# A change to a kernel

A Trainium2 kernel in raw Bass. Each change is traced through the code before it is run; then its result is given, and at the end why.

## The inputs

From the reference program:

~~~python
kernel_name = 'mk_sandwich_d1_jaxref_r8_4e29d8'
~~~

The reference program's inputs, by name, type and shape:

~~~text
L0_attn_x: float32 [16, 512, 128]
L0_attn_ln_w: float32 [4, 128]
L0_attn_ln_b: float32 [4, 128]
L0_attn_log_dt: float32 [4, 128]
L0_attn_A_re_log: float32 [4, 128, 32]
L0_attn_A_im: float32 [4, 128, 32]
L0_attn_C_re: float32 [4, 128, 32]
L0_attn_C_im: float32 [4, 128, 32]
L0_attn_D_skip: float32 [4, 128]
L0_attn_W_out: float32 [4, 256, 128]
L0_attn_b_out: float32 [4, 256]
L0_ffn_w1: float32 [8, 512, 128]
L0_ffn_w2: float32 [8, 128, 256]
L0_ffn_router_w: float32 [8, 128]
~~~

## The kernel

This version passes the check below. Parts that the changes do not touch are left out, as marked.

~~~python
import concourse.bass as bass
from concourse import mybir
from contextlib import ExitStack
P = 128
NL, H, N = 4, 128, 32
B, L = 16, 512
J = L // P
TILES = J * B
CHUNK = 16
# ... lines 10 to 15 stand in the diff
SLOTS = 4
KPAD = 128
KROW = KPAD + L
# ... lines 19 to 24 stand in the diff
AX = mybir.AxisListType
TWO_PI = 6.283185307179586
TWO_PI_HI = 6.28125
TWO_PI_LO = TWO_PI - TWO_PI_HI
Z_SCALE = 1024.0
K_SCALE = 8192.0
ROUND = 12582912.0
PI = 3.1415925
class Steps:
    def __init__(self, eng, sem, base=0):
        self.eng, self.sem, self.base, self.n = eng, sem, base, 0
    def done(self, ins):
        ins.then_inc(self.sem, 1)
# ... lines 38 to 45 stand in the diff
            return ctx.enter_context(nc.sbuf_tensor(name, shape, F32))
        def sem(name):
            return ctx.enter_context(nc.semaphore(name))
        bank = [ctx.enter_context(nc.psum_tensor(f"bank{i}", [P, 512], F32)) for i in range(8)]
        hres = sb("hres", [P, TILES, H])
        zbuf = sb("zbuf", [P, TILES * H])
        ybuf = sb("ybuf", [P, TILES, H])
# ... lines 53 to 55 left out
        z_tok = zbuf[:, :].rearrange("p (t h) -> p t h", h=H)
        toep_flat = toep[:, :, :, :].rearrange("p s g l -> p (s g l)")
        ln_tmp = sb("ln_tmp", [P, CHUNK, H])
        stats = sb("stats", [P, CHUNK, 6])
        mean = sb("mean", [P, CHUNK])
# ... lines 61 to 63 left out
        rstd = sb("rstd", [P, CHUNK])
# ... lines 65 to 67 left out
        ident = sb("ident", [P, P])
# ... lines 69 to 90 left out
        iota = sb("iota", [P, NB + NA])
# ... lines 92 to 95 left out
        ybuf_flat = ybuf[:, :, :].rearrange("p t h -> p (t h)")
# ... lines 97 to 99 left out
        q_cnt = big(toep_flat, 6 * H * NA, NB)
        p_ang = big(toep_flat, 0, NA)
        p_cnt = big(toep_flat, H * NA, NA)
        p_mag = big(toep_flat, 2 * H * NA, NA)
        p_sin = big(toep_flat, 3 * H * NA, NA)
        p_t1 = big(toep_flat, 4 * H * NA, NA)
        p_t2 = big(toep_flat, 5 * H * NA, NA)
# ... lines 107 to 119 stand in the diff
        s_act, s_wo, s_bo, s_bh = sem("act_steps"), sem("wo_ready"), sem("bo_ready"), sem("bo_halved")
        s_exp1, s_small, s_pmag, s_pcyc = sem("exp_small"), sem("small_ready"), sem("p_mag_in"), sem("p_cycles")
        s_e2 = sem("act_small_done")
        s_qmag_in, s_pmag_done, s_qmag_done = sem("q_mag_in"), sem("p_mag_done"), sem("q_mag_done")
        s_qk, s_qcyc, s_ptrig, s_qtrig = sem("q_count_used"), sem("q_cycles"), sem("p_trig"), sem("q_trig")
        s_cp, s_qready, s_dpad = sem("cp_ready"), sem("q_ready"), sem("dpad_ready")
        s_blk, s_kps, s_ksb = sem("blk_staged"), sem("kernel_psum"), sem("kernel_evacuated")
        s_blk0 = sem("blk_zeroed")
        s_same0, s_same, s_bound_in, s_bound, s_pw, s_pwT, s_unscale = (
            sem("same_layer_zeroed"), sem("same_layer_ready"), sem("bound_terms"), sem("bound_psum"),
            sem("unscale_rows"), sem("unscale_psum"), sem("unscale_ready"))
        s_norm_in, s_norm, s_wmul, s_zf, s_z1 = (sem("norm_in"), sem("normalized"), sem("weighted"),
                                                 sem("z_float"), sem("z_high"))
        s_ones = sem("ones_ready")
        s_brow = sem("b_rows_loaded")
        s_lnw_cur = sem("lnw_cur_ready")
        s_lnw, s_k1 = sem("ln_weights_scaled"), sem("kernel_high")
        s_kd, s_kz = sem("kernels_stored"), sem("pad_stored")
        s_var, s_rstd = sem("ln_var"), sem("ln_rstd")
        s_toep = [sem(f"toep_loaded{s}") for s in range(SLOTS)]
        s_z, s_conv, s_y = sem("z_ready"), sem("conv_done"), sem("y_ready")
# ... lines 141 to 150 stand in the diff
        def _(sp):
            sp.dma_start(par[:, 0, :], a_re_log).then_inc(s_par, 16)
            for layer in range(NL):
                sp.dma_start(par[layer * N:(layer + 1) * N, 1, :],
                             bass.AP(log_dt.tensor, layer * H, [[0, N], [1, H]])).then_inc(s_par, 16)
            for k, row_of in ((5, ln_w), (6, ln_b), (7, d_skip)):
                for layer in range(NL):
                    sp.dma_start(par[layer * N:(layer + 1) * N, k, :],
                                 bass.AP(row_of.tensor, layer * H, [[0, N], [1, H]])).then_inc(s_scale, 16)
# ... lines 160 to 162 left out
            sp.dma_start(hres[:, :, :], x).then_inc(s_x, 16)
            sp.dma_start(lnw[:, 0:NL, :], bass.AP(ln_w.tensor, 0, [[0, P], [H, NL], [1, H]])).then_inc(s_wts, 16)
            sp.dma_start(lnb[:, 0:NL, :], bass.AP(ln_b.tensor, 0, [[0, P], [H, NL], [1, H]])).then_inc(s_wts, 16)
            sp.dma_start(wo[:, :, :], w_out).then_inc(s_wts, 16)
            sp.dma_start(bo[:, :, :], b_out).then_inc(s_wts, 16)
            sp.dma_start(router_sb[:, :], router).then_inc(s_wts, 16)
# ... lines 169 to 174 stand in the diff
                sp.dma_start(kd[layer, :, KPAD:KROW, :].rearrange("h (a b) k -> a h (b k)", b=NB),
                             k_sb[layer * NA:(layer + 1) * NA].rearrange("p h b k -> p h (b k)")).then_inc(s_kd, 16)
            sp.wait_ge(s_kd, 16 * NL)
            sp.wait_ge(s_kz, 16)
            with sp.Fori(0, NL) as layer:
                with sp.Fori(0, GROUPS // SLOTS) as g:
                    for s in range(SLOTS):
                        sp.wait_ge(s_conv, layer * GROUPS + g * SLOTS + s + 1)
                        first = KPAD - (P - 1)
                        src = bass.AP(kd, layer * (H * KROW * 2) + g * (SLOTS * GROUP * KROW * 2)
                                      + (s * GROUP * KROW + first) * 2, [[2, P], [KROW * 2, GROUP], [1, 2 * L]])
# ... lines 186 to 199 stand in the diff
            nc.gpsimd.memset(ln_tmp[:, 0:4, :], 0.0).then_inc(s_const, 1)
# ... lines 201 to 208 stand in the diff
            nc.gpsimd.memset(neg_half[:, :], -0.5).then_inc(s_sel, 1)
            nc.gpsimd.memset(half_pi[:, :], TWO_PI / 4).then_inc(s_iota, 1)
            nc.gpsimd.memset(lnw[:, NL, :], Z_SCALE).then_inc(s_sel, 1)
# ... lines 212 to 219 left out
            nc.gpsimd.affine_select(out=ident[:, :], in_=ident[:, :], compare_op=ALU.not_equal, fill=1.0,
                                    base=0, pattern=[[-1, P]], channel_multiplier=1).then_inc(s_sel, 1)
            nc.gpsimd.affine_select(out=d_sel[:, :, 0:1], in_=d_sel[:, :, 0:1], compare_op=ALU.not_equal, fill=1.0,
                                    base=0, pattern=[[-N, NL], [0, 1]], channel_multiplier=1).then_inc(s_sel, 1)
# ... lines 224 to 231 left out
            def root(i):
                pool.wait_ge(s_var, i + 1)
                nc.gpsimd.tensor_tensor(rstd[:, :], var[:, :], neg_half[:, :], ALU.pow).then_inc(s_rstd, 1)
            def weigh(i, w):
                pool.wait_ge(s_norm, (i + 1) * CHUNK)
                nc.gpsimd.tensor_tensor(ln_tmp[:, :, :], ln_tmp[:, :, :],
                                        w.to_broadcast([P, CHUNK, H]), ALU.mult).then_inc(s_wmul, 1)
            for c in range(CHUNKS):
                root(2 * c)
                root(2 * c + 1)
# ... lines 242 to 244 left out
            with pool.Fori(0, NL) as layer:
                for c in range(CHUNKS):
                    root(2 * CHUNKS + layer * CHUNKS + c)
# ... lines 248 to 255 stand in the diff
            act.wait_ge(s_par, 16 * (4 + NL))
            A(sm[:, 0, :], par[:, 1, :], ACT.Exp).then_inc(s_exp1, 1)
            A(sm[:, 2, :], par[:, 0, :], ACT.Exp).then_inc(s_exp1, 1)
            act.wait_ge(s_small, 1)
            A(sm[:, 3, :], sm[:, 1, :], ACT.Tanh, scale=0.5).then_inc(s_exp1, 1)
            act.wait_ge(s_pmag, 1)
            A(p_mag, p_mag, ACT.Exp).then_inc(s_pmag_done, 1)
# ... lines 263 to 269 stand in the diff
            A(sm[:, 7, :], sm[:, 4, :], ACT.Abs).then_inc(s_act, 1)
            A(p_sin, p_ang, ACT.Sin).then_inc(s_ptrig, 1)
            act.wait_ge(s_ptrig, 1)
            A(p_ang, p_ang, ACT.Abs).then_inc(s_act, 1)
            act.wait_ge(s_act, 2)
            A(sm[:, 8, :], sm[:, 7, :], ACT.Sin, bias=half_pi[:, 0:1], scale=-1.0).then_inc(s_e2, 1)
            A(p_cnt, p_ang, ACT.Sin, bias=half_pi[:, 0:1], scale=-1.0).then_inc(s_ptrig, 1)
            act.wait_ge(s_qcyc, 2)
            A(q_im, q_ang, ACT.Sin, scale=-1.0).then_inc(s_qtrig, 1)
            act.wait_ge(s_qtrig, 1)
            A(q_ang, q_ang, ACT.Abs).then_inc(s_act, 1)
            act.wait_ge(s_act, 3)
            act.wait_ge(s_qmag_done, 1)
            A(q_re, q_ang, ACT.Sin, bias=half_pi[:, 0:1], scale=-1.0).then_inc(s_qtrig, 1)
# ... lines 284 to 312 left out
            with act.Fori(0, NL) as layer:
# ... lines 314 to 323 left out
                def gelu(q):
# ... lines 325 to 327 left out
                    A(g_act[:, q % 2, :, :], back, ACT.Gelu_apprx_tanh, scale=unscale_cur[:, 0:1]).then_inc(s_gelu, 1)
                def tanh(q):
                    act.wait_ge(s_w, layer * QUADS + q + 1)
                    act.wait_ge(s_glu, layer * QUADS + q + 1)
                    A(g_tanh[:, q % 2, :], bank[4 + q % 2][:, :], ACT.Tanh, scale=0.5,
                      bias=bo_cur[:, 1:2]).then_inc(s_glu_in, 1)
                for q in range(QUADS + 6):
                    if q < QUADS:
                        gelu(q)
                    if 0 < q <= QUADS:
                        tanh(q - 1)
                    c, k = divmod(q - 7, 4)
                    if k == 0 and 0 <= c < CHUNKS:
                        normalize(CHUNKS + layer * CHUNKS + c, lambda k: hres[:, c * CHUNK + k, :])
# ... lines 342 to 358 stand in the diff
            pe.wait_ge(s_same, NL)
            pe.wait_ge(s_bound_in, 1)
            MM(bank[2][:, 0:H], same_layer, sm[:, 0, :], start=True, stop=True).then_inc(s_bound, 1)
            pe.wait_ge(s_pw, 1)
            nc.tensor.transpose(bank[3][:, 0:P], sm[:, 0, :], ident[:, :]).then_inc(s_pwT, 1)
            pe.wait_ge(s_sel, 7)
            pe.sem_inc(s_kps, 2)
            pe.wait_ge(s_dpad, 1)
            pe.wait_ge(s_qready, 1)
            with pe.Fori(0, 4) as g2:
                for s in range(2):
# ... lines 370 to 373 left out
                    for c in range(16):
                        for k, q in ((0, q_re), (1, q_im)):
                            last = MM(bank[s][0:NL * NA, c * NB:(c + 1) * NB],
# ... lines 377 to 383 left out
            with pe.Fori(0, NL) as layer:
                pe.wait_ge(s_z, (layer + 1) * CHUNKS)
                for g in range(GROUPS):
                    pe.wait_ge(s_toep[g % SLOTS], (layer * (GROUPS // SLOTS) + g // SLOTS + 1) * 16)
                    pe.wait_ge(s_y, layer * GROUPS + g + 1)
                    for c in range(GROUP):
                        dst = bank[(g % 2) * 2 + c // 4][:, :].rearrange("p (c k t) -> p c k t", c=4, k=2)[:, c % 4]
                        for d in range(J):
                            for k in range(2):
                                last = MM(dst[:, :, d * B:], toep16[:, g % SLOTS, c, d * P:(d + 1) * P, k],
# ... lines 394 to 398 left out
                def forward(q):
                    for t in range(4):
                        last = nc.tensor.transpose(bank[q % 2][:, t * P:(t + 1) * P], ybuf[:, q * 4 + t, :], ident[:, :])
                    last.then_inc(s_yT, 1)
                def weights(q):
# ... lines 404 to 408 left out
                    MM(bank[2 + q % 2][:, :], bu_cur[:, :], ones[:, :], start=False, stop=True).then_inc(s_w, 1)
                def backward(q):
                    pe.wait_ge(s_glu, 2 + layer * QUADS + q + 1)
                    pe.wait_ge(s_hadd, layer * QUADS + q + 1)
                    for t in range(4):
                        last = nc.tensor.transpose(bank[6 + q % 2][:, t * P:(t + 1) * P],
                                                   g_out[:, q % 2, t * P:(t + 1) * P], ident[:, :])
                    last.then_inc(s_back, 1)
                forward(0)
                for q in range(QUADS + 2):
                    if q + 1 < QUADS:
                        forward(q + 1)
                    if q < QUADS:
# ... lines 422 to 467 stand in the diff
            TT, STT, TS = V.tensor_tensor, V.scalar_tensor_tensor, V.tensor_scalar
# ... lines 469 to 476 stand in the diff
                st.after()
                st.done(TS(cnt, cnt, ROUND, None, ALU.subtract))
                st.after()
                st.done(STT(ang, cnt, -TWO_PI_HI, ang, ALU.mult, ALU.add))
                st.after()
                st.done(STT(ang, cnt, -TWO_PI_LO, ang, ALU.mult, ALU.add))
                st.after()
                if after_count is not None:
                    dve.sem_inc(after_count, 1)
                return TS(ang, ang, PI, -PI, ALU.min, ALU.max)
            def over(v, n):
                return v.unsqueeze(2).to_broadcast([P, H, n])
            st.done(V.memset(d_row, 0.0))
            dve.wait_ge(s_exp1, 2)
            STT(sm[:, 1, :], sm[:, 2, :], -1.0, sm[:, 0, :], ALU.mult, ALU.mult).then_inc(s_small, 1)
# ... lines 492 to 498 stand in the diff
            turns(sm[:, 4, :], sm[:, 10, :]).then_inc(s_pcyc, 1)
            turns(p_ang, p_cnt).then_inc(s_pcyc, 1)
            turns(q_ang, q_cnt, s_qcyc).then_inc(s_qcyc, 1)
# ... lines 502 to 575 left out
            for layer in range(NL):
# ... lines 577 to 587 left out
                last = STT(lnw[:, layer, :], lnw[:, layer, :], Z_SCALE, work[0], ALU.mult, ALU.mult)
# ... lines 589 to 609 left out
            with dve.Fori(0, 4) as g2:
                for s in range(2):
                    dve.wait_ge(s_kps, 2 + g2 * 2 + s + 1)
                    k_ps = bank[s][0:NL * NA, :].rearrange("p (c b) -> p c b", b=NB)
                    part = [k_sb[:, bass.ds((g2 * 2 + s) * 16, 16), :, k] for k in range(2)]
# ... lines 615 to 617 left out
            def moments(sp, tiles, chunk_no):
                if tiles is not None:
                    for k in range(CHUNK):
                        sp.done(V.bn_stats(stats[:, k, :], tiles(k)))
                sp.after()
                sp.done(TT(mean[:, :], stats[:, :, 1], stats[:, :, 4], ALU.add))
                sp.done(TT(diff[:, :], stats[:, :, 1], stats[:, :, 4], ALU.subtract))
                sp.done(TT(m2[:, :], stats[:, :, 2], stats[:, :, 5], ALU.add))
                sp.after()
                sp.done(TS(mean[:, :], mean[:, :], 0.5, None, ALU.mult))
                sp.done(STT(diff[:, :], diff[:, :], 0.25, diff[:, :], ALU.mult, ALU.mult))
                sp.done(TS(m2[:, :], m2[:, :], 1.0 / H, EPS, ALU.mult, ALU.add))
                sp.after()
                TT(var[:, :], m2[:, :], diff[:, :], ALU.add).then_inc(s_var, 1)
# ... lines 632 to 634 left out
            def bias(i, which):
                dve.wait_ge(s_wmul, i + 1)
                TT(ln_tmp[:, :, :], ln_tmp[:, :, :], lnb[:, which, :].to_broadcast([P, CHUNK, H]),
                   ALU.add).then_inc(s_zf, 1)
            def low_part(i, c):
                dve.wait_ge(s_z1, i + 1)
                hi, lo = (z_conv[:, :, k, c * CHUNK:(c + 1) * CHUNK].rearrange("p h t -> p t h") for k in range(2))
                TT(lo, ln_tmp[:, :, :], hi, ALU.subtract).then_inc(s_z, 1)
            def row(buf, t):
                return buf[:, bass.ds(t, 1), :].rearrange("p a h -> p (a h)")
            dve.wait_ge(s_x, 16)
            dve.wait_ge(s_wts, 16 * 5)
            dve.wait_ge(s_sel, 7)
            dve.wait_ge(s_kps, 2 + 8)
            V.memset(ones, 1.0).then_inc(s_ones, 1)
            dve.wait_ge(s_kz, 16)
            for c in range(CHUNKS):
                tiles = lambda k: hres[:, c * CHUNK + k, :]
                moments(st, tiles, c * 2)
                dve.wait_ge(s_rstd, 2 * c + 1)
                for k in range(CHUNK):
                    st.done(TS(tiles(k), tiles(k), mean[:, k:k + 1], rstd[:, k:k + 1], ALU.subtract, ALU.mult))
                st.after()
                moments(st, tiles, c * 2 + 1)
# ... lines 659 to 662 left out
            dve.sem_inc(s_y, 2)
            with dve.Fori(0, NL) as layer:
                sp = Steps(dve, s_lay_dve, layer * LAYER_STEPS)
                for g in range(GROUPS):
                    dve.wait_ge(s_conv, SLOTS + layer * GROUPS + g + 1)
                    for half in range(2):
                        src = bank[(g % 2) * 2 + half][:, :].rearrange("p (c k t) -> p c t k", c=4, k=2)
                        dst = ybuf[:, :, g * GROUP + half * 4:g * GROUP + half * 4 + 4].rearrange("p t c -> p c t")
                        last = V.tensor_reduce(dst, src, AX.X, ALU.add)
# ... lines 672 to 704 left out
            for c in range(CHUNKS):
                tiles = slice(c * CHUNK, (c + 1) * CHUNK)
# ... lines 707 to 712 left out
                moments(st, lambda k: hres[:, c * CHUNK + k, :], done + c)
                dve.wait_ge(s_rstd, done + c + 1)
                for k in range(CHUNK):
                    last = TS(ybuf[:, c * CHUNK + k, :], hres[:, c * CHUNK + k, :], mean[:, k:k + 1], rstd[:, k:k + 1],
                              ALU.subtract, ALU.mult)
# ... lines 718 to 794 stand in the diff
    import numpy as np
    import concourse.bacc as bacc
    from concourse.bass_utils import run_bass_kernel_spmd
    g = {k: np.asarray(v) for k, v in inputs.items()}
    x = g["L0_attn_x"].reshape(B, J, P, H)[:, :, ::-1, :].transpose(2, 1, 0, 3).reshape(P, TILES, H)
    modes = {k: g["L0_attn_" + k].transpose(0, 2, 1).reshape(NL * N, H) for k in ("A_re_log", "A_im", "C_re", "C_im")}
# ... lines 801 to 807 stand in the diff
    for name, a in zip(_NAMES, laid):
        a = np.ascontiguousarray(a)
        arrays[f"in_{name}"] = a
        args.append(nc.dram_tensor(f"in_{name}", a.shape, mybir.dt.from_np(a.dtype), kind="ExternalInput").ap())
    args.append(nc.dram_tensor("out_0", (P, TILES, H), F32, kind="ExternalOutput").ap())
# ... lines 813 to 816 left out
~~~

## The check

Each version is built for the chip and then run in the instruction-level simulator with its race detector on. The run must end, and the outputs must be finite and agree with the reference within bounds. A version can fail by a data race, a semaphore race, a deadlock, NaN or inf, wrong values, a read of memory that it has not written, or a refusal by the build. The simulator fills memory that was never written with NaN and refuses most reads of bytes that still belong to an earlier tile.

## Change 1, to the kernel above

~~~diff
--- before.py
+++ after.py
@@ -10,6 +10,7 @@
 CHUNKS = TILES // CHUNK
 QUADS = TILES // 4
 E, I = 8, 256
+XT = 2 * CHUNK + E
 NA, NB = 16, 32
 GROUP = 8
 GROUPS = H // GROUP
@@ -19,6 +20,8 @@
 EPS = 1e-5
 F32 = mybir.dt.float32
 F16 = mybir.dt.float16
+BF16 = mybir.dt.bfloat16
+I32 = mybir.dt.int32
 U32 = mybir.dt.uint32
 ALU = mybir.AluOpType
 ACT = mybir.ActivationFunctionType
@@ -38,8 +41,21 @@
         self.n += 1
     def after(self):
         self.eng.wait_ge(self.sem, self.base + self.n)
+def n_at(n):
+    return n if isinstance(n, int) else XT // 2
+def tile_steps(eng, step):
+    for n in range(6):
+        step(n, n % 4, n // 4)
+    with eng.Fori(0, (XT - 10) // 4) as i:
+        for k in range(4):
+            n = 6 + k
+            step(i * 4 + n, n % 4, i + n // 4)
+    for n in range(6 + (XT - 10) // 4 * 4, XT + 2):
+        step(n, n % 4, n // 4)
 def build(nc, x, a_re_log, a_im, c_re, c_im, log_dt, d_skip, ln_w, ln_b, w_out, b_out, b_rows, w1, w2, router, out):
     kd = nc.dram_tensor("kernels_dram", [NL, H, KROW, 2], F16)
+    z_sorted = nc.dram_tensor("z_sorted", [CHUNKS * XT * P, H], F32)
+    y_sorted = nc.dram_tensor("y_sorted", [CHUNKS * XT * P, H], F32)
     ctx = ExitStack()
     with ctx:
         def sb(name, shape):
@@ -107,13 +123,38 @@
         cp_blk = toep_flat[:, 4 * H * NA:6 * H * NA].rearrange("p (s k c l a) -> p s k c l a", s=2, k=2, c=16, l=NL)
         k_sb = q_ang[0:NL * NA].bitcast(F16).rearrange("p h (b k) -> p h b k", k=2)
         zeros = ln_tmp[:, 0:4, :]
-        w1_sb = toep_flat[:, 10240:11264].rearrange("p (s n) -> p s n", s=2)
-        w2_sb = toep_flat[:, 11264:11776].rearrange("p (s c n) -> p s c n", s=2, c=2)
         router_sb = sb("router_sb", [P, E])
-        route = toep_flat[:, 0:12 * TILES * E].rearrange("p (k t e) -> p k t e", k=12, e=E)
-        rank = sb("rank", [P, E])
-        gate_act = toep_flat[:, 11776:12800].rearrange("p (c n) -> p c n", c=2)
-        inner = toep_flat[:, 8192:8192 + 2048].rearrange("p (s c n) -> p s c n", s=2, c=2)
+        at = [0]
+        def part(n, *dims):
+            piece = toep_flat[:, at[0]:at[0] + n]
+            at[0] += n
+            return piece
+        w1_sb = part(E * 2 * I).rearrange("p (e n) -> p e n", e=E)
+        w2_sb = part(E * 2 * H).rearrange("p (e c n) -> p e c n", e=E, c=2)
+        route = part(12 * CHUNK * E).rearrange("p (k t e) -> p k t e", k=12, e=E)
+        z2T = part(1024).rearrange("p (s n) -> p s n", s=2)
+        x_tile = part(4 * H).rearrange("p (s n) -> p s n", s=4)
+        xT = part(2 * P).rearrange("p (s n) -> p s n", s=2)
+        gate_act = part(2 * I).rearrange("p (s n) -> p s n", s=2)
+        inner = part(2 * I).rearrange("p (s n) -> p s n", s=2)
+        innerT = part(2 * I).rearrange("p (s n) -> p s n", s=2)
+        y_tile = part(4 * H).rearrange("p (s n) -> p s n", s=4)
+        slot = part(2 * TILES).bitcast(U32).rearrange("p (k t) -> p k t", k=2)
+        weight = part(2 * TILES).rearrange("p (k t) -> p k t", k=2)
+        slot_f = part(2 * CHUNK).rearrange("p (k t) -> p k t", k=2)
+        n_tiles, ends, base, work8 = (part(E) for _ in range(4))
+        past = part(XT * E).rearrange("p (i e) -> p i e", e=E)
+        owner_f = part(XT)
+        owner = part(CHUNKS * XT).bitcast(I32).rearrange("p (c i) -> p c i", c=CHUNKS)
+        mask = part(CHUNK * E // 2).bitcast(BF16).rearrange("p (t e) -> p t e", e=E)
+        below = part(P // 2).bitcast(BF16)
+        all_ones = part(P // 2).bitcast(BF16)
+        tile_no = part(XT)
+        ones8 = part(E)
+        rank = part(E)
+        y_of = [zbuf[:, 0:CHUNK * H * 2], zbuf[:, CHUNK * H * 2:CHUNK * H * 4],
+                ybuf_flat[:, 0:CHUNK * H * 2], ybuf_flat[:, CHUNK * H * 2:CHUNK * H * 4]]
+        y_of = [y.rearrange("p (k t h) -> p k t h", k=2, h=H) for y in y_of]
         s_x, s_par, s_wts, s_dskip, s_scale = sem("x_loaded"), sem("par_loaded"), sem("weights_loaded"), sem("dskip_loaded"), sem("scale_rows_loaded")
         s_const, s_iota, s_sel = sem("const_ready"), sem("iota_ready"), sem("sel_ready")
         s_dve, s_ln_dve, s_lay_dve = sem("dve_steps"), sem("ln_steps"), sem("layer_dve_steps")
@@ -141,10 +182,16 @@
         s_yT, s_gelu, s_w, s_glu_in = sem("yT_done"), sem("gelu_done"), sem("w_done"), sem("glu_in")
         s_glu, s_back, s_hadd = sem("glu_done"), sem("back_done"), sem("h_added")
         s_x2, s_z2, s_z2T, s_z2sb = sem("x_reloaded"), sem("z2_ready"), sem("z2T_psum"), sem("z2T_ready")
-        s_rt, s_rexp_in, s_rexp, s_ew = sem("router_done"), sem("router_exp_in"), sem("router_exp"), sem("ew_ready")
-        s_w1 = [sem(f"expert_w{s}") for s in range(2)]
-        s_up, s_silu, s_inner, s_yexp, s_acc = (sem("up_done"), sem("silu_done"), sem("inner_ready"),
-                                                sem("expert_y"), sem("acc_done"))
+        s_logits, s_lread, s_rexp, s_mask = sem("logits"), sem("logits_read"), sem("router_exp"), sem("mask_ready")
+        s_prefix, s_slots, s_mc = sem("prefix_psum"), sem("slots_ready"), sem("moe_const")
+        s_fill, s_ew = sem("sorted_zeroed"), sem("expert_weights")
+        s_scat = [sem(f"scattered{c}") for c in range(CHUNKS)]
+        s_gath = [sem(f"gathered{c}") for c in range(CHUNKS)]
+        s_xt = [sem(f"x_tile_loaded{k}") for k in range(4)]
+        s_yt = [sem(f"expert_y_stored{k}") for k in range(4)]
+        s_xT, s_xTsb, s_hid, s_silu, s_inner = (sem("xT_psum"), sem("xT_ready"), sem("hidden_psum"),
+                                                sem("silu_done"), sem("inner_ready"))
+        s_iT, s_iTsb, s_yps, s_yout = (sem("innerT_psum"), sem("innerT_ready"), sem("expert_y_psum"), sem("expert_y_ready"))
         s_res, s_out = sem("result_ready"), sem("out_stored")
         block = ctx.enter_context(nc.Block())
         @block.sync
@@ -169,6 +216,9 @@
             sp.wait_ge(s_const, 1)
             sp.dma_start(kd[:, :, 0:KPAD, :].rearrange("l h k i -> h l (k i)"),
                          zeros.bitcast(F16)).then_inc(s_kz, 16)
+            sp.dma_start(z_sorted[:, :].rearrange("(p n k) h -> p n (k h)", p=P, k=4),
+                         ln_tmp[:, 0:4, :].rearrange("p a h -> p (a h)").unsqueeze(1)
+                         .to_broadcast([P, CHUNKS * XT // 4, 4 * H])).then_inc(s_fill, 16)
             sp.wait_ge(s_ksb, 2 + H // 16)
             sp.dma_start(b_row, b_rows[:, 0, :].rearrange("(o l) h -> o l h", o=1)).then_inc(s_brow, 16)
             for layer in range(NL):
@@ -186,14 +236,32 @@
                         sp.dma_start(toep16[:, s].rearrange("p g l k -> p g (l k)"), src).then_inc(s_toep[s], 16)
             sp.wait_ge(s_yT, NL * TILES // 4)
             sp.dma_start(ybuf[:, :, :], x).then_inc(s_x2, 16)
-            for e in range(E):
-                if e >= 2:
-                    sp.wait_ge(s_yexp, (e - 1) * QUADS)
-                sp.dma_start(w1_sb[:, e % 2, :], w1[e, :, :]).then_inc(s_w1[e % 2], 16)
-                sp.dma_start(w2_sb[:, e % 2, :, :], w2[e, :, :, :]).then_inc(s_w1[e % 2], 16)
+            sp.dma_start(w1_sb, w1).then_inc(s_ew, 16)
+            sp.dma_start(w2_sb, w2).then_inc(s_ew, 16)
+            def load(n, k):
+                sp.dma_start(x_tile[:, k, :], z_sorted[bass.ds(n * P, P), :]).then_inc(s_xt[k], 16)
+            def store(n, k):
+                sp.wait_ge(s_yout, n + 1)
+                sp.dma_start(y_sorted[bass.ds(n * P, P), :], y_tile[:, k, :]).then_inc(s_yt[k], 16)
+            for c in range(CHUNKS):
+                first = c * XT
+                if c == 0:
+                    sp.wait_ge(s_scat[0], 16 * 2 * CHUNK)
+                    for k in range(4):
+                        load(k, k)
+                with sp.Fori(0, XT // 4 - 1) as i:
+                    for k in range(4):
+                        store(i * 4 + (first + k), k)
+                        load(i * 4 + (first + 4 + k), k)
+                for k in range(4):
+                    store(first + XT - 4 + k, k)
+                    if c + 1 < CHUNKS:
+                        if k == 0:
+                            sp.wait_ge(s_scat[c + 1], 16 * 2 * CHUNK)
+                        load(first + XT + k, k)
             for c in range(CHUNKS):
                 sp.wait_ge(s_res, c + 1)
-                sp.dma_start(out[:, c * CHUNK:(c + 1) * CHUNK, :], z_tok[:, c * CHUNK:(c + 1) * CHUNK, :]).then_inc(s_out, 16)
+                sp.dma_start(out[:, c * CHUNK:(c + 1) * CHUNK, :], hres[:, c * CHUNK:(c + 1) * CHUNK, :]).then_inc(s_out, 16)
             sp.wait_ge(s_out, 16 * CHUNKS)
         @block.gpsimd
         def _(pool):
@@ -201,8 +269,6 @@
             nc.gpsimd.iota(iota[:, 0:NB], pattern=[[1, NB]], base=0, channel_multiplier=0,
                            allow_small_or_imprecise_dtypes=True).then_inc(s_iota, 1)
             nc.gpsimd.iota(iota[:, NB:NB + NA], pattern=[[NB, NA]], base=0, channel_multiplier=0,
-                           allow_small_or_imprecise_dtypes=True).then_inc(s_iota, 1)
-            nc.gpsimd.iota(rank[:, :], pattern=[[-1, E]], base=E, channel_multiplier=0,
                            allow_small_or_imprecise_dtypes=True).then_inc(s_iota, 1)
             nc.gpsimd.memset(ident[:, :], 0.0).then_inc(s_sel, 1)
             nc.gpsimd.memset(d_sel[:, :, :], 0.0).then_inc(s_sel, 1)
@@ -248,8 +314,50 @@
                     if c == 0:
                         pool.wait_ge(s_lnw_cur, layer + 1)
                     weigh(CHUNKS + layer * CHUNKS + c, lnw_cur[:, :, :])
-            for c in range(2 * CHUNKS):
-                root(2 * CHUNKS + NL * CHUNKS + c)
+            pool.wait_ge(s_conv, SLOTS + NL * GROUPS)
+            nc.gpsimd.iota(rank, pattern=[[-1, E]], base=E, channel_multiplier=0,
+                           allow_small_or_imprecise_dtypes=True).then_inc(s_mc, 1)
+            nc.gpsimd.iota(tile_no, pattern=[[1, XT]], base=0, channel_multiplier=0,
+                           allow_small_or_imprecise_dtypes=True).then_inc(s_mc, 1)
+            nc.gpsimd.memset(ones8, 1.0).then_inc(s_mc, 1)
+            nc.gpsimd.memset(all_ones, 1.0).then_inc(s_mc, 1)
+            pool.wait_ge(s_mc, 4)
+            nc.gpsimd.affine_select(out=below, in_=all_ones, compare_op=ALU.is_gt, fill=0.0,
+                                    base=0, pattern=[[1, P]], channel_multiplier=-1).then_inc(s_mc, 1)
+            done = 2 * CHUNKS + NL * CHUNKS
+            def scatter(c):
+                pool.wait_ge(s_slots, c + 1)
+                if c == 0:
+                    pool.wait_ge(s_fill, 16)
+                for k in range(2):
+                    for t in range(c * CHUNK, (c + 1) * CHUNK):
+                        nc.gpsimd.indirect_dma_start(
+                            out=z_sorted[:, :], out_offset=bass.IndirectOffsetOnAxis(ap=slot[:, k, t:t + 1], axis=0),
+                            in_=ybuf[:, t, :], in_offset=None).then_inc(s_scat[c], 16)
+            def gather(c):
+                for k in range(4):
+                    pool.wait_ge(s_yt[k], 16 * (c + 1) * (XT // 4))
+                for k in range(2):
+                    for t in range(CHUNK):
+                        nc.gpsimd.indirect_dma_start(
+                            out=y_of[c][:, k, t, :], out_offset=None, in_=y_sorted[:, :],
+                            in_offset=bass.IndirectOffsetOnAxis(ap=slot[:, k, c * CHUNK + t:c * CHUNK + t + 1], axis=0)
+                        ).then_inc(s_gath[c], 16)
+            root(done)
+            root(done + 1)
+            scatter(0)
+            root(done + 2)
+            scatter(1)
+            root(done + 3)
+            scatter(2)
+            scatter(3)
+            for c in range(CHUNKS):
+                if c == 2:
+                    pool.wait_ge(s_scat[2], 16 * 2 * CHUNK)
+                    pool.wait_ge(s_scat[3], 16 * 2 * CHUNK)
+                gather(c)
+            for c in range(CHUNKS):
+                root(done + CHUNKS + c)
         @block.scalar
         def _(act):
             A = nc.scalar.activation
@@ -263,7 +371,7 @@
             act.wait_ge(s_qmag_in, 1)
             act.wait_ge(s_qcyc, 1)
             A(q_cnt, q_re, ACT.Exp).then_inc(s_qmag_done, 1)
-            act.wait_ge(s_iota, 4)
+            act.wait_ge(s_iota, 3)
             act.wait_ge(s_pcyc, 2)
             A(sm[:, 5, :], sm[:, 4, :], ACT.Sin).then_inc(s_e2, 1)
             A(sm[:, 6, :], sm[:, 4, :], ACT.Sin, scale=0.5).then_inc(s_e2, 1)
@@ -342,17 +450,34 @@
                     c, k = divmod(q - 9, 4)
                     if k == 0 and 0 <= c < CHUNKS:
                         high_part(CHUNKS + layer * CHUNKS + c, c)
-            for q in range(QUADS):
-                act.wait_ge(s_z2T, q + 1)
-                A(zbuf[:, q * 512:(q + 1) * 512], bank[q % 2][:, :], ACT.Copy).then_inc(s_z2sb, 1)
-            act.wait_ge(s_rexp_in, 1)
-            A(route[:, 1], route[:, 0], ACT.Exp).then_inc(s_rexp, 1)
-            with act.Fori(0, E) as e:
-                with act.Fori(0, 4) as qc:
-                    for k in range(4):
-                        for c in range(2):
-                            act.wait_ge(s_up, ((e * 4 + qc) * 4 + k) * 2 + c + 1)
-                            A(gate_act[:, c, :], bank[2 * c][:, :], ACT.Silu).then_inc(s_silu, 1)
+            for c in range(CHUNKS):
+                for q in range(c * 4, c * 4 + 4):
+                    act.wait_ge(s_z2T, q + 1)
+                    A(z2T[:, q % 2, :], bank[q % 2][:, :], ACT.Copy).then_inc(s_z2sb, 1)
+                act.wait_ge(s_lread, c + 1)
+                A(route[:, 1], route[:, 0], ACT.Exp).then_inc(s_rexp, 1)
+            def xT_copy(n, k):
+                act.wait_ge(s_xT, n + 1)
+                A(xT[:, k % 2, :], bank[k % 2][:, 0:P], ACT.Copy).then_inc(s_xTsb, 1)
+            def silu(n, k):
+                act.wait_ge(s_hid, n + 1)
+                A(gate_act[:, k % 2, :], bank[2 + k % 2][:, 0:I], ACT.Silu).then_inc(s_silu, 1)
+            def step(first, n, k, d4):
+                if n_at(n) < XT - 1:
+                    xT_copy(first + n + 1, k + 1)
+                if n_at(n) < XT:
+                    silu(first + n, k)
+                if n_at(n) >= 2:
+                    m = (k - 2) % 4
+                    act.wait_ge(s_yps, first + n - 1)
+                    rounds = first // 4 + (d4 if k >= 2 else d4 - 1)
+                    if not (isinstance(rounds, int) and rounds < 1):
+                        act.wait_ge(s_yt[m], rounds * 16)
+                    A(y_tile[:, m, :], bank[6 + m % 2][:, 0:H], ACT.Copy).then_inc(s_yout, 1)
+            for c in range(CHUNKS):
+                first = c * XT
+                xT_copy(first, 0)
+                tile_steps(act, lambda n, k, d4: step(first, n, k, d4))
         @block.tensor
         def _(pe):
             MM = nc.tensor.matmul
@@ -422,46 +547,72 @@
                         weights(q)
                     if q >= 2:
                         backward(q - 2)
-            pe.wait_ge(s_z2, CHUNKS)
-            for q in range(QUADS + 1):
-                if q < QUADS:
-                    if q >= 2:
-                        pe.wait_ge(s_z2sb, q - 1)
-                    for t in range(4):
-                        last = nc.tensor.transpose(bank[q % 2][:, t * P:(t + 1) * P], ybuf[:, q * 4 + t, :], ident[:, :])
-                    last.then_inc(s_z2T, 1)
-                if q > 0:
-                    pe.wait_ge(s_z2sb, q)
-                    for t in range(q * 4 - 4, q * 4):
-                        last = MM(bank[7][:, t * E:(t + 1) * E], zbuf[:, t * P:(t + 1) * P], router_sb[:, :],
-                                  start=True, stop=True)
-            last.then_inc(s_rt, 1)
-            with pe.Fori(0, E // 2) as e2:
-                for s in range(2):
-                    with pe.Fori(0, QUADS // 4) as qc:
-                        pe.wait_ge(s_w1[s], (e2 + 1) * 32)
-                        at = (e2 * 2 + s) * QUADS + qc * 4
-                        def up(k, c):
-                            pe.wait_ge(s_inner, (at + k) * 2 + c + 1)
-                            z = zbuf[:, bass.ds((qc * 4 + k) * 512, 512)]
-                            MM(bank[2 * c][:, :], w1_sb[:, s, c * P:(c + 1) * P], z, start=True, stop=True)
-                            MM(bank[2 * c + 1][:, :], w1_sb[:, s, I + c * P:I + (c + 1) * P], z,
-                               start=True, stop=True).then_inc(s_up, 1)
-                        def down(k):
-                            pe.wait_ge(s_inner, 2 + (at + k + 1) * 2)
-                            pe.wait_ge(s_acc, at + k + 1)
-                            for t in range(4):
-                                for c in range(2):
-                                    last = MM(bank[4 + k % 2][:, t * P:(t + 1) * P], inner[:, k % 2, c, t * P:(t + 1) * P],
-                                              w2_sb[:, s, c, :], start=(c == 0), stop=(c == 1))
-                            last.then_inc(s_yexp, 1)
-                        for k in range(5):
-                            if k < 4:
-                                up(k, 0)
-                            if k > 0:
-                                down(k - 1)
-                            if k < 4:
-                                up(k, 1)
+            pe.wait_ge(s_mc, 5)
+            for c in range(CHUNKS):
+                pe.wait_ge(s_z2, c + 1)
+                for q in range(c * 4, c * 4 + 5):
+                    if q < c * 4 + 4:
+                        if q >= 2:
+                            pe.wait_ge(s_z2sb, q - 1)
+                        for t in range(4):
+                            last = nc.tensor.transpose(bank[q % 2][:, t * P:(t + 1) * P], ybuf[:, q * 4 + t, :], ident[:, :])
+                        last.then_inc(s_z2T, 1)
+                    if q > c * 4:
+                        pe.wait_ge(s_z2sb, q)
+                        if q == c * 4 + 1 and c > 0:
+                            pe.wait_ge(s_lread, c)
+                        for t in range(4):
+                            at_t = ((q - 1) % 4 * 4 + t) * E
+                            last = MM(bank[6][:, at_t:at_t + E], z2T[:, (q - 1) % 2, t * P:(t + 1) * P], router_sb[:, :],
+                                      start=True, stop=True)
+                last.then_inc(s_logits, 1)
+                pe.wait_ge(s_mask, c + 1)
+                if c > 0:
+                    pe.wait_ge(s_slots, c)
+                flat = mask.rearrange("p t e -> p (t e)")
+                MM(bank[7][:, 0:CHUNK * E], below, flat, start=True, stop=False)
+                for t in range(CHUNK - 1):
+                    MM(bank[7][:, (t + 1) * E:CHUNK * E].rearrange("p (t e) -> p t e", e=E), all_ones,
+                       mask[:, t:t + 1, :].to_broadcast([P, CHUNK - 1 - t, E]), start=False, stop=(t == CHUNK - 2))
+                for t in range(CHUNK):
+                    last = MM(bank[7][:, CHUNK * E:CHUNK * E + E], all_ones, mask[:, t, :],
+                              start=(t == 0), stop=(t == CHUNK - 1))
+                last.then_inc(s_prefix, 1)
+            pe.wait_ge(s_ew, 32)
+            pe.wait_ge(s_slots, CHUNKS)
+            def transpose_in(n, k, rounds):
+                pe.wait_ge(s_xt[k % 4], rounds * 16)
+                nc.tensor.transpose(bank[k % 2][:, 0:P], x_tile[:, k % 4, :], ident[:, :]).then_inc(s_xT, 1)
+            def step(c, n, k, d4):
+                first = c * XT
+                if n_at(n) < XT - 1:
+                    transpose_in(first + n + 1, (k + 1) % 4, first // 4 + d4 + (1 if k < 3 else 2))
+                if n_at(n) < XT:
+                    e = pe.value_load(owner[0:1, c, bass.ds(n, 1)], min_val=0, max_val=E - 1)
+                    pe.wait_ge(s_xTsb, first + n + 1)
+                    MM(bank[2 + k % 2][:, :], xT[:, k % 2, :], w1_sb[:, bass.ds(e, 1), :].rearrange("p a n -> p (a n)"),
+                       start=True, stop=True).then_inc(s_hid, 1)
+                if 1 <= n_at(n) < XT + 1:
+                    m = (k - 1) % 2
+                    pe.wait_ge(s_inner, first + n)
+                    for half in range(2):
+                        last = nc.tensor.transpose(bank[4 + m][:, half * P:(half + 1) * P],
+                                                   inner[:, m, half * P:(half + 1) * P], ident[:, :])
+                    last.then_inc(s_iT, 1)
+                if n_at(n) >= 2:
+                    e = pe.value_load(owner[0:1, c, bass.ds(n - 2, 1)], min_val=0, max_val=E - 1)
+                    m = k % 2
+                    pe.wait_ge(s_iTsb, first + n - 1)
+                    if not (isinstance(first + n, int) and first + n < 4):
+                        pe.wait_ge(s_yout, first + n - 3)
+                    for half in range(2):
+                        last = MM(bank[6 + m][:, 0:H], innerT[:, m, half * P:(half + 1) * P],
+                                  w2_sb[:, bass.ds(e, 1), half, :].rearrange("p a n -> p (a n)"),
+                                  start=(half == 0), stop=(half == 1))
+                    last.then_inc(s_yps, 1)
+            for c in range(CHUNKS):
+                transpose_in(c * XT, 0, c * XT // 4 + 1)
+                tile_steps(pe, lambda n, k, d4: step(c, n, k, d4))
         @block.vector
         def _(dve):
             V = nc.vector
@@ -469,8 +620,6 @@
             dve.sem_inc(s_ksb, 2)
             dve.sem_inc(s_glu, 2)
             dve.sem_inc(s_hadd, 2)
-            dve.sem_inc(s_inner, 2)
-            dve.sem_inc(s_acc, 2)
             st = Steps(dve, s_dve)
             def turns(ang, cnt, after_count=None):
                 st.done(TS(cnt, ang, 1.0 / TWO_PI, ROUND, ALU.mult, ALU.add))
@@ -492,7 +641,7 @@
             st.done(TT(sm[:, 9, :], par[:, 2, :], sm[:, 0, :], ALU.mult))
             st.after()
             st.done(V.tensor_copy(sm[:, 4, :], sm[:, 9, :]))
-            dve.wait_ge(s_iota, 4)
+            dve.wait_ge(s_iota, 3)
             st.done(TT(p_ang, over(sm[:, 9, :], NA), iota[:, NB:NB + NA].unsqueeze(1).to_broadcast([P, H, NA]), ALU.mult))
             st.done(TT(q_ang, over(sm[:, 9, :], NB), iota[:, 0:NB].unsqueeze(1).to_broadcast([P, H, NB]), ALU.mult))
             st.after()
@@ -718,77 +867,102 @@
                     if k < CHUNK - 1:
                         st.done(last)
                 last.then_inc(s_z2, 1)
-            dve.wait_ge(s_rt, 1)
-            gates = bank[7][:, :].rearrange("p (t e) -> p t e", e=E)
-            R = [route[:, k] for k in range(12)]
-            one = [route[:, k, :, 0:1] for k in range(12)]
-            def wide(v):
-                return v.to_broadcast([P, TILES, E])
-            ranks = rank[:, :].unsqueeze(1).to_broadcast([P, TILES, E])
-            st.done(V.tensor_reduce(one[2], gates, AX.X, ALU.max))
-            st.after()
-            TT(R[0], gates, wide(one[2]), ALU.subtract).then_inc(s_rexp_in, 1)
-            dve.wait_ge(s_rexp, 1)
-            st.done(V.tensor_reduce(one[3], R[1], AX.X, ALU.add))
-            st.after()
-            st.done(V.reciprocal(one[4], one[3]))
-            st.after()
-            st.done(TT(R[5], R[1], wide(one[4]), ALU.mult))
-            st.after()
-            st.done(V.tensor_copy(R[6], R[5]))
-            st.after()
-            picks = []
-            for hot in (10, 11):
-                st.done(V.tensor_reduce(one[7], R[6], AX.X, ALU.max))
-                st.after()
-                st.done(TT(R[8], R[6], wide(one[7]), ALU.is_equal))
-                st.after()
-                st.done(TT(R[8], R[8], ranks, ALU.mult))
-                st.after()
-                st.done(V.tensor_reduce(one[9], R[8], AX.X, ALU.max))
-                st.after()
-                st.done(TT(R[hot], R[8], wide(one[9]), ALU.is_equal))
-                st.after()
-                st.done(STT(R[6], R[hot], -2.0, R[6], ALU.mult, ALU.add))
-                st.after()
-            st.done(TT(R[10], R[10], R[11], ALU.add))
-            st.after()
-            st.done(TT(R[10], R[10], R[5], ALU.mult))
-            st.done(V.memset(ybuf[:, :, :], 0.0))
-            st.after()
-            with dve.Fori(0, E) as e:
-                with dve.Fori(0, QUADS // 4) as qc:
-                    at = (e * (QUADS // 4) + qc) * 4
-                    def product(k, c):
-                        dve.wait_ge(s_silu, (at + k) * 2 + c + 1)
-                        TT(inner[:, k % 2, c, :], bank[2 * c + 1][:, :], gate_act[:, c, :], ALU.mult).then_inc(s_inner, 1)
-                    def accumulate(k):
-                        dve.wait_ge(s_yexp, at + k + 1)
-                        dve.wait_ge(s_acc, at + k + 1)
-                        for t in range(4):
-                            tile = qc * 16 + k * 4 + t
-                            acc = row(ybuf, tile)
-                            ew = route[:, 10, bass.ds(tile, 1), bass.ds(e, 1)].rearrange("p a b -> p (a b)")
-                            last = STT(acc, bank[4 + k % 2][:, t * P:(t + 1) * P], ew, acc, ALU.mult, ALU.add)
-                        last.then_inc(s_acc, 1)
-                    for k in range(5):
-                        if k < 4:
-                            product(k, 0)
-                        if k > 0:
-                            accumulate(k - 1)
-                        if k < 4:
-                            product(k, 1)
-            dve.wait_ge(s_acc, 2 + E * QUADS)
-            done += CHUNKS
-            for c in range(CHUNKS):
+                R = [route[:, k] for k in range(12)]
+                one = [route[:, k, :, 0:1] for k in range(12)]
+                def wide(v):
+                    return v.to_broadcast([P, CHUNK, E])
+                if c == 0:
+                    dve.wait_ge(s_mc, 5)
+                dve.wait_ge(s_logits, c + 1)
+                gates = bank[6][:, 0:CHUNK * E].rearrange("p (t e) -> p t e", e=E)
+                st.done(V.tensor_reduce(one[2], gates, AX.X, ALU.max))
+                st.after()
+                TT(R[0], gates, wide(one[2]), ALU.subtract).then_inc(s_lread, 1)
+                dve.wait_ge(s_rexp, c + 1)
+                st.done(V.tensor_reduce(one[3], R[1], AX.X, ALU.add))
+                st.after()
+                st.done(V.reciprocal(one[4], one[3]))
+                st.after()
+                st.done(TT(R[5], R[1], wide(one[4]), ALU.mult))
+                st.after()
+                left = R[5]
+                for hot in (10, 11):
+                    st.done(V.tensor_reduce(one[7], left, AX.X, ALU.max))
+                    st.after()
+                    st.done(TT(R[8], left, wide(one[7]), ALU.is_equal))
+                    st.after()
+                    st.done(TT(R[8], R[8], rank.unsqueeze(1).to_broadcast([P, CHUNK, E]), ALU.mult))
+                    st.after()
+                    st.done(V.tensor_reduce(one[9], R[8], AX.X, ALU.max))
+                    st.after()
+                    st.done(TT(R[hot], R[8], wide(one[9]), ALU.is_equal))
+                    st.after()
+                    if hot == 10:
+                        st.done(STT(R[6], R[hot], -2.0, R[5], ALU.mult, ALU.add))
+                        st.after()
+                        left = R[6]
+                TT(mask, R[10], R[11], ALU.add).then_inc(s_mask, 1)
+                for k in range(2):
+                    st.done(TT(R[8 + k], R[10 + k], R[5], ALU.mult))
+                st.after()
+                for k in range(2):
+                    st.done(V.tensor_reduce(weight[:, k, tiles].unsqueeze(2), R[8 + k], AX.X, ALU.add))
+                dve.wait_ge(s_prefix, c + 1)
+                count = bank[7][:, CHUNK * E:CHUNK * E + E]
+                st.done(TS(n_tiles, count, 1.0 / P, (P - 1.0) / P - 0.5 + 0.5 / P, ALU.mult, ALU.add))
+                st.after()
+                st.done(TS(n_tiles, n_tiles, ROUND, None, ALU.add))
+                st.after()
+                st.done(TS(n_tiles, n_tiles, ROUND, None, ALU.subtract))
+                st.after()
+                st.done(V.tensor_tensor_scan(ends, ones8, n_tiles, 0.0, ALU.mult, ALU.add))
+                st.after()
+                st.done(TT(base, ends, n_tiles, ALU.subtract))
+                st.done(TT(past[0:1], tile_no[0:1].unsqueeze(2).to_broadcast([1, XT, E]),
+                           ends[0:1].unsqueeze(1).to_broadcast([1, XT, E]), ALU.is_ge))
+                st.after()
+                st.done(TS(base, base, float(P), float(c * XT * P), ALU.mult, ALU.add))
+                st.done(V.tensor_reduce(owner_f[0:1].unsqueeze(2), past[0:1], AX.X, ALU.add))
+                st.after()
+                st.done(TS(owner[0:1, c, :], owner_f[0:1], E - 1.0, None, ALU.min))
+                places = bank[7][:, 0:CHUNK * E].rearrange("p (t e) -> p t e", e=E)
+                st.done(TT(R[7], places, base.unsqueeze(1).to_broadcast([P, CHUNK, E]), ALU.add))
+                st.after()
+                for k in range(2):
+                    st.done(TT(R[2 + k], R[10 + k], R[7], ALU.mult))
+                st.after()
+                for k in range(2):
+                    st.done(V.tensor_reduce(slot_f[:, k, :].unsqueeze(2), R[2 + k], AX.X, ALU.add))
+                st.after()
+                V.tensor_copy(slot[:, :, tiles], slot_f[:, :, :]).then_inc(s_slots, 1)
+            def step(first, n, k):
+                if n_at(n) < XT:
+                    dve.wait_ge(s_silu, first + n + 1)
+                    TT(inner[:, k % 2, :], bank[2 + k % 2][:, I:2 * I], gate_act[:, k % 2, :], ALU.mult).then_inc(s_inner, 1)
+                if 1 <= n_at(n) < XT + 1:
+                    m = (k - 1) % 2
+                    dve.wait_ge(s_iT, first + n)
+                    V.tensor_copy(innerT[:, m, :], bank[4 + m][:, 0:I]).then_inc(s_iTsb, 1)
+            for c in range(CHUNKS):
+                tile_steps(dve, lambda n, k, d4: step(c * XT, n, k))
+            for c in range(CHUNKS):
+                dve.wait_ge(s_gath[c], 16 * 2 * CHUNK)
+                y1, y2 = y_of[c][:, 0], y_of[c][:, 1]
+                w = [weight[:, k, c * CHUNK:(c + 1) * CHUNK].unsqueeze(2).to_broadcast([P, CHUNK, H]) for k in range(2)]
+                st.done(TT(y1, y1, w[0], ALU.mult))
+                st.done(TT(y2, y2, w[1], ALU.mult))
+                st.after()
+                st.done(TT(y1, y1, y2, ALU.add))
+                st.after()
+                moments(st, lambda k: y1[:, k, :], None)
+                dve.wait_ge(s_rstd, done + CHUNKS + c + 1)
+                wide_mean, wide_rstd = (v[:, :].unsqueeze(2).to_broadcast([P, CHUNK, H]) for v in (mean, rstd))
+                st.done(TT(y1, y1, wide_mean, ALU.subtract))
+                st.after()
+                st.done(TT(y1, y1, wide_rstd, ALU.mult))
+                st.after()
                 tiles = slice(c * CHUNK, (c + 1) * CHUNK)
-                moments(st, lambda k: ybuf[:, c * CHUNK + k, :], done + c)
-                dve.wait_ge(s_rstd, done + c + 1)
-                for k in range(CHUNK):
-                    t = c * CHUNK + k
-                    st.done(TS(ybuf[:, t, :], ybuf[:, t, :], mean[:, k:k + 1], rstd[:, k:k + 1], ALU.subtract, ALU.mult))
-                st.after()
-                TT(z_tok[:, tiles, :], ybuf[:, tiles, :], hres[:, tiles, :], ALU.add).then_inc(s_res, 1)
+                TT(hres[:, tiles, :], y1, hres[:, tiles, :], ALU.add).then_inc(s_res, 1)
 _NAMES = ("x", "a_re_log", "a_im", "c_re", "c_im", "log_dt", "d_skip", "ln_w", "ln_b", "w_out", "b_out", "b_rows",
           "w1", "w2", "router")
 def kernel(**inputs):
@@ -801,7 +975,8 @@
     laid = [x, modes["A_re_log"], modes["A_im"], modes["C_re"], modes["C_im"],
             g["L0_attn_log_dt"], g["L0_attn_D_skip"], g["L0_attn_ln_w"], g["L0_attn_ln_b"],
             g["L0_attn_W_out"].transpose(2, 0, 1), g["L0_attn_b_out"].reshape(NL, 2, H).transpose(2, 0, 1),
-            g["L0_attn_b_out"].reshape(NL, 2, H), g["L0_ffn_w1"].transpose(0, 2, 1), g["L0_ffn_w2"].reshape(E, H, 2, P).transpose(0, 3, 2, 1),
+            g["L0_attn_b_out"].reshape(NL, 2, H), g["L0_ffn_w1"].transpose(2, 0, 1),
+            g["L0_ffn_w2"].reshape(E, H, 2, P).transpose(3, 0, 2, 1),
             g["L0_ffn_router_w"].T]
     nc = bacc.Bacc("TRN2", target_bir_lowering=False, num_devices=1)
     arrays, args = {}, []
~~~

### Trace

1. The hunks in order.
 - Constants: `XT = 2*16+8 = 40`, plus dtypes, `n_at` and `tile_steps`.
 - DRAM: `z_sorted` and `y_sorted`, each 4*40*128 = 20480 rows of 128.
 - Views over `toep_flat` by `part`. `y_of` lies over `zbuf` and `ybuf`.
 - Semaphores: the router and expert ones are replaced; `s_fill`, `s_scat`, `s_gath`, `s_xt`, `s_yt` and others are new.
 - Sync: a fill DMA from `ln_tmp`, resident weights, tile loads and stores, output from `hres`.
 - Pool: one early iota goes; late constants, scatters, gathers and roots come.
 - Scalar: `s_iota` wait 3, `z2T` copies, exp per chunk, pipelined steps.
 - Tensor: logits in bank 6, prefix counts in bank 7, expert steps over banks 0 to 7.
 - Vector: routing per chunk, slots, products, final combine. Host: w1 and w2 layouts.

2. Views. The last offset is summed: w1 4096, w2 6144, route 7680, z2T 8704, x_tile 9216, xT 9472, gate_act 9984, inner 10496, innerT 11008, y_tile 11520, slot 11648, weight 11776, slot_f 11808, four rows 11840, past 12160, owner_f 12200, owner 12360, three bf16 pieces 12552, the rest 12608. `q_cnt` already reaches 12288+4096 = 16384, so all fit. Pool writes after `s_conv` reaches SLOTS+NL*GROUPS, and the weight loads follow the last `s_yT`, so the last convolution has finished with these bytes.

3. `s_iota`: two iotas and `half_pi` give 3, and both printed waits ask for 3. Consistent.

4. The fill DMA is next: `in` is `ln_tmp[:, 0:4, :]` broadcast 40 times, `out` is all of `z_sorted`, with `.then_inc(s_fill, 16)`. The memset precedes it through `s_const`. The size is 20480*128*4 bytes, about 10.5 MB, tens of microseconds at the HBM rate. Who holds `ln_tmp` still until that read ends? The only wait on this new name is `pool.wait_ge(s_fill, 16)` in `scatter(0)`, after all four layers. No unchanged, omitted line can name `s_fill`.

5. Who overwrites `ln_tmp`? `weigh` on pool writes `ln_tmp[:, :, :]`, and `bias` on vector does too, both in the first normalization and in every layer. The guard before that normalization is `dve.wait_ge(s_kz, 16)`, which counts the pad store issued before the fill. Could it also order the fill? No: it is an earlier DMA's completion. Could a later DMA on the sync queue do so? Sync waits `s_kd` and `s_kz`, then loads toeplitz tiles, without waiting `s_fill`. The Trainium skill's DMA page says completion is not FIFO per issuing engine and that the ordering an author has is the completion semaphore. So the read of `ln_tmp` and the write by `weigh(0, ...)` have no edge between them. Slow setup work may hide this in time, but no increment makes it an order.

6. Routing. A chunk has 4096 assignments; 32 full tiles plus at most 8 partial ones stay within 40. The rounding gives count 0 → 0.496 → 0, 1 → 0.504 → 1, 128 → 1.496 → 1, 129 → 1.504 → 2. `below[p,m]` is 1 for m > p, so the product counts earlier tokens. The `all_ones` broadcasts add tile t to tiles t+1..15. Does the second `start` in bank 7 spoil the prefix? The Trainium skill's PSUM page says it clears bits, not data, and that prefix group has ended. Its values survive.

7. Bank 6 for chunk c+1 waits `s_lread` c+1 at the first logits matmul. `mask` is rewritten only after vector passed `s_prefix`. Bank 7 waits `s_slots`. `z2T[:, q%2]` is rewritten after transpose q, which tensor issues after matmul q-2. These hold.

8. `tile_steps`: 0..5, then 7 trips covering 6..33, then 34..41. At n=6, k=2, d4=i+1; the copy of tile 4 asks for `s_yt` round 1+i, which is right. At n=7 the next transpose uses slot 0 and round d4+2 = i+3; tile 8's third load is round 3. At n=41, tile 39 is finished, and chunk 1 starts at round 11.

9. Expert banks. Bank 2+n%2 at n: step n-1 waited `s_inner` first+n-1, so tile n-2 was consumed. Bank 4+m for tile n-1: step n-1 waited `s_iTsb` for tile n-3. Bank 6+m for tile n-2: `s_yout` first+n-3 covers tile n-4. At the start, `s_slots` = 4 covers the router's reads. Is there a wait cycle? Tensor step n needs scalar's `xT_copy` n and silu n-1, both issued before the scalar wait that needs step n. None found.

10. Gathers. `y_of[2]` and `y_of[3]` cover `ybuf`; gather 2 waits scatters 2 and 3, while scatters 0 and 1 precede the loads and stores behind `s_yt`. Gather 1 waits 16*2*10 = 320. Slots name disjoint rows per chunk, so other chunks' traffic touches other rows. The four roots interleave without blocking vector, and the last four follow all gathers.

11. Host layouts: w1 becomes [H,E,2I] and w2 [P,E,2,H], matching the views. The output reads `hres` after `s_res`.

12. The arithmetic and the expert pipeline trace clean. The fault met first is the source of the zero fill: a long DMA still entitled to read `ln_tmp` when the first layer normalization writes it, with its completion awaited only by the late scatter. Expected report: two unordered SBUF accesses. The doubt is whether the timing or an unseen dependency shields it.

Verdict before the run: it fails with a data race (chance of passing: 25 in 100).

### Result

The version failed with a data race.

~~~text
RaceCondition: Single-core race (core 0)
WRITE(ln_tmp) without proper synchronization with prior op READ(ln_tmp) that updates sorted_zeroed to 16, but this WRITE only waited on sorted_zeroed >= 0. The prior op is SDMA packets on HWDGE queue of SP (qSPDynamicHW) engines 0,1,2,3,4,5,6,7,8,9,10,11,12,13,14,15 (#27 on engine 0).
Prior Instruction I-80 :  SP DMACopy out=[dt.float32@z_sorted_set:[[512, 5120], [1, 1], [1, 512]]] in=[dt.float32@ln_tmp_set:[[2048, 128], [0, 40], [1, 512]]] queue=qSPDynamicHW mode=Copy oob_is_err=True cce_op=AluOpType.bypass single_packet=False ant_dge_precooked=False  update:S[sorted_zeroed]+=16
Current Instruction I-1585 : ACT Activation wait:S[norm_in]>=1 out=[dt.float32@ln_tmp_set:[[2048, 128], [1, 128]]] in=[dt.float32@hres_set:[[8192, 128], [1, 128]], dt.float32@shift_set:[[16, 128], [1, 1]], dt.float32@rstd_set:[[16, 128], [1, 1]], 0] func=ActivationFunctionType.Identity  update:S[normalized]++1
~~~

## Trying a fix

Steps 4 and 5 found this fault. Prior I-80 is the fill, updating `sorted_zeroed` to 16; current I-1585 is a scalar write of `ln_tmp`, waiting for `norm_in` 1, and the message gives `sorted_zeroed` at 0. Vector must await `s_fill` beside `s_kz`, before the first normalization.

~~~diff
--- before.py
+++ after.py
@@ -798,4 +798,5 @@
             V.memset(ones, 1.0).then_inc(s_ones, 1)
             dve.wait_ge(s_kz, 16)
+            dve.wait_ge(s_fill, 16)
             for c in range(CHUNKS):
                 tiles = lambda k: hres[:, c * CHUNK + k, :]
~~~

The added wait precedes the first moments, and the scalar write follows them, likely through the `norm_in` increment, as it already did for the pad store. The fill needs only `s_const`, so no wait cycle appears, and 16 is its full count. The later wait in `scatter(0)` stays valid. The main risk is a second fault that the early stop hid: the indirect scatters and gathers, the left-out moments lines, or the expert pipeline. Chance of passing: 77 in 100.

The patched version passed the check.

The pass confirms that awaiting `s_fill` on vector orders the fill's read before the write of `ln_tmp`; it proves nothing about a chip, where the patched version was not run. The patch cures the fault and keeps the whole change. It gives up the overlap of the fill with the first `moments`, whose printed lines do not touch `ln_tmp`. A source buffer that nothing rewrites would also do, given space. The link through `norm_in` rests on left-out lines.

## Why change 1 failed

The rule comes from the message and from the Trainium skill's DMA page: before a compute engine rewrites bytes that a DMA reads, something it waits for must show that the read has ended. That DMA's own completion semaphore shows it; the completion of an earlier DMA does not. In the printed lines of the kernel before the change, the pad store was the only DMA that read `ln_tmp`, and the `s_kz` wait covered it.

The missing order is real on a chip, but the code limits the effect. A late read would put normalized values where zeros were meant. Scattered rows are rewritten after `s_fill`; the other rows feed only their own expert rows, which no `slot` gathers. The output should survive finite values there; not run.

The trace in hindsight. Steps 4 and 5 decided it, and they hold. Step 5 named the write by `weigh(0, ...)`, which is also unordered; the message reports an earlier write of the same normalization, the scalar Activation, whose first call stands in left-out lines. The result settles the doubt of step 12 about an unseen dependency: none shields the read. The trace named no second fault, and the patched version's pass showed none in the simulator. That pass supports the routing and the expert pipeline of steps 6 to 9, and step 10's claim that the chunks' traffic touches disjoint rows of the shared `z_sorted` and `y_sorted`, for the inputs that the check ran.

To carry over. When a DMA that reads a scratch buffer is added, check that the buffer's next writer is ordered after the new DMA's read, most simply by a wait on its own semaphore. A wait on an earlier DMA does not cover it.
